# A change to a kernel

A Trainium2 kernel in Tile. Each change is traced through the code before it is run; then its result is given, and at the end why.

## The inputs

From the reference program:

~~~python
kernel_name = 'mk_hybrid_d1_jaxref_r4_47b1bc'
~~~

The reference program's inputs, by name, type and shape:

~~~text
L0_attn_a_x: float32 [16, 1024, 256]
L0_attn_a_Wqkv: float32 [256, 768]
L0_attn_a_Wproj: float32 [256, 256]
L0_attn_b_in_proj_w: float32 [1024, 256]
L0_attn_b_conv_w: float32 [512, 4]
L0_attn_b_conv_b: float32 [512]
L0_attn_b_x_proj_w: float32 [48, 512]
L0_attn_b_dt_proj_w: float32 [512, 16]
L0_attn_b_dt_proj_b: float32 [512]
L0_attn_b_A_log: float32 [512, 16]
L0_attn_b_D: float32 [512]
L0_attn_b_out_proj_w: float32 [256, 512]
L0_attn_b_mlp_w1: float32 [1024, 256]
L0_attn_b_mlp_w2: float32 [256, 1024]
L0_ffn_weight: float32 [256, 256]
L0_ffn_bias: float32 [256]
~~~

## The kernel

This version passes the check below. Parts that the changes do not touch are left out, as marked.

~~~python
import heapq
from contextlib import ExitStack
import numpy as np
import concourse.bass as bass
import concourse.tile as tile
from concourse import mybir
from concourse._compat import with_exitstack
F32 = mybir.dt.float32
BF16 = mybir.dt.bfloat16
F32R = mybir.dt.float32r
I32 = mybir.dt.int32
AF = mybir.ActivationFunctionType
ALU = mybir.AluOpType
AX = mybir.AxisListType
B, T, C = 16, 1024, 256
P = 128
NT = T // P
KC = C // P
NH, DH = 16, 16
HT = T // 2
HNT = NT // 2
DI, DS, DR, DCONV = 512, 16, 16, 4
ND = DI // P
NF = 4 * C // P
VW = DH + 1
VPAD = NH * VW + 16
LN_EPS = 1e-5
RMS_EPS = 1.1920929e-07
EXP_BITS = 0x7F800000
MASKED = -(2.0**126)
MAGIC = 1.5 * 2.0**21
@with_exitstack
def block_kernel(ctx: ExitStack, tc: tile.TileContext, a, out: bass.AP):
    PSUM = bass.MemoryType.PSUM
    wp = ctx.enter_context(tc.tile_pool(name="buffers", bufs=1))
    pools = {
        "sbuf": wp,
        "dram": ctx.enter_context(tc.tile_pool(name="dram", bufs=1, space=bass.MemoryType.DRAM)),
        "psum": ctx.enter_context(tc.tile_pool(name="psum", bufs=1, space=PSUM)),
    }
    ctx.enter_context(tc.manual_schedule())
    raw = tc.nc
    g = Graph(raw, pools)
    nc = g
    def ps_tile():
        return g.tile([P, 512], "ps", 4, "psum", as_needed=True)
    def w4_tile(tag="w4"):
        return g.tile([P, 2, HT + 4], tag, W4)[:, :, 0:HT]
    def t2_tile(tag):
        return g.tile([P, 2, C], tag, BUFS[tag])
    def dram(shape, tag, bufs=6):
        return g.tile(shape, tag, bufs, "dram")
    def load(name, shape, view, dtype=F32):
        t = wp.tile(shape, dtype, tag=name, name=name)
        raw.sync.dma_start(out=t, in_=view)
        return t
    ident = load("ident", [P, P], a["c_ident"])
    g.slots_of("a2", [P, 2, C], bufs=BUFS["a2"])
    g.slots_of("o2", [P, 2, C], bufs=BUFS["o2"])
    cmask = g.slots["a2"].aps[0][:, 0, 0:P]
    raw.sync.dma_start(out=cmask, in_=a["c_mask"])
    ident_h = wp.tile([P, P], BF16, tag="ident_h", name="ident_h")
    raw.vector.tensor_copy(ident_h, ident)
    mask_h = wp.tile([P, P], BF16, tag="mask_h", name="mask_h")
    raw.vector.tensor_copy(mask_h, cmask)
    masked_h = wp.tile([P, P], BF16, tag="masked_h", name="masked_h")
    raw.vector.memset(masked_h, MASKED)
    neghalf = wp.tile([P, NT], F32, tag="neghalf", name="neghalf")
    raw.vector.memset(neghalf, -0.5)
    qkv_v = a["Wqkv"].rearrange("(c p) n -> p c n", p=P)
    wqk = load("wqk", [P, KC, 2 * C], qkv_v[:, :, 0 : 2 * C])
    raw.vector.tensor_scalar_mul(wqk[:, :, 0:C], wqk[:, :, 0:C], 0.25)
    wv = load("wv", [P, KC, C], qkv_v[:, :, 2 * C :])
    wproj = load("wproj", [P, KC, C], a["Wproj"].rearrange("(c p) n -> p c n", p=P))
    xpw = load("xpw", [P, ND, DR + 2 * DS], a["xp_wT"].rearrange("(c p) n -> p c n", p=P))
    dtw = load("dtw", [DR, DI], a["dt_wT"])
    outw = load("outw", [P, ND, C], a["out_wT"].rearrange("(c p) n -> p c n", p=P))
    w1 = load("w1", [P, KC, 4 * C], a["w1T"].rearrange("(c p) n -> p c n", p=P))
    w2 = load("w2", [P, NF, C], a["w2T"].rearrange("(c p) n -> p c n", p=P))
    convw = load("convw", [P, ND, DCONV], a["conv_w"].rearrange("(c p) k -> p c k", p=P))
    convb = load("convb", [P, ND], a["conv_bT"])
    for t in (outw, w2, convw, convb):
        raw.vector.tensor_scalar_mul(t, t, 0.5)
    dtb = load("dtb", [P, ND], a["dt_bT"])
    dskip = load("dskip", [P, ND], a["DT"])
    amat = load("amat", [P, ND * DS], a["A_log"])
    ysel = load("ysel", [P, 2, 32], a["c_ysel"])
    raw.scalar.activation(amat, amat, AF.Exp)
    raw.vector.tensor_scalar_mul(amat, amat, -1.0)
    bias = wp.tile([P, C], F32R, tag="bias", name="bias")
    ones = wp.tile([P, P], F32R, tag="ones", name="ones")
    braw = g.slots["o2"].aps[0]
    raw.sync.dma_start(out=braw[:, 0], in_=a["bias"].partition_broadcast(P))
    raw.vector.memset(bias.bitcast(F32), 0.0)
    raw.vector.memset(ones.bitcast(F32), 0.0)
    for p0 in (0, 32):
        raw.vector.memset(ones[p0 : p0 + 1].bitcast(F32), 1.0)
    raw.vector.tensor_copy(braw[:, 1].bitcast(F32R), braw[:, 0])
    raw.vector.tensor_copy(bias[0:1], braw[0:1, 1])
    raw.vector.tensor_tensor(
        out=bias[32:33], in0=braw[32:33, 0], in1=braw[32:33, 1], op=ALU.subtract
    )
    vaug = wp.tile([P, BUFS["vaug"], VPAD], F32, tag="vaug", name="vaug")
    raw.vector.memset(vaug, 0.0)
    raw.vector.memset(vaug[:, :, 0 : NH * VW].rearrange("p t (h d) -> p t h d", d=VW)[:, :, :, DH : DH + 1], 1.0)
    g.preset("vaug", [vaug[:, i] for i in range(BUFS["vaug"])])
    conv_carry = wp.tile([P, 4, 2, DCONV - 1], F32, tag="conv_carry", name="conv_carry")
    g.preset("conv_carry", [conv_carry[:, i] for i in range(4)])
    h_carry = wp.tile([P, BUFS["carry"], 2], F32, tag="h_carry", name="h_carry")
    g.preset("carry", [h_carry[:, i] for i in range(BUFS["carry"])])
    has = []
    for i in range(BUFS["ha"]):
        t = wp.tile([P, 2, HT + 1], F32, tag=f"ha{i}", name=f"ha{i}")
        raw.gpsimd.memset(t[:, :, 0:1], 0.0)
        has.append(t)
    g.preset("ha", has)
    for rows, n, tag in ((2, HT, "qt"), (2, HT, "kt"), (2, HT // 2, "dk")):
        made = []
        for i in range(BUFS[tag]):
            t = wp.tile([P, rows, n], F32R, tag=f"{tag}{i}", name=f"{tag}{i}")
            raw.gpsimd.memset(t[NR:P].bitcast(F32), 0.0)
            if tag == "kt":
                raw.gpsimd.memset(t[SH : SH + 2].bitcast(F32), 1.0)
            made.append(t)
        g.preset(tag, made)
    fold = load("fold", [P, 64], a["c_fold"])
    zeros = wp.tile([P, 32], F32, tag="zeros", name="zeros")
    raw.vector.memset(zeros, 0.0)
    def small(shape, tag, name):
        return g.tile(shape, f"{tag}_{name}", 2)
    def rstd_of(src, n, name):
        r = small([P, n], "rstd", name)
        nc.gpsimd.tensor_tensor(out=r, in0=src, in1=neghalf[:, 0:n], op=ALU.pow)
        return r
    def layernorm(x, dst, name):
        n = x.shape[1]
        st = small([P, n, 6], "st", name)
        mv = small([P, n, 2], "mv", name)
        with g.group():
            for i in range(n):
                nc.vector.bn_stats(out=st[:, i, :], in_=x[:, i, :])
                nc.vector.bn_aggr(out=mv[:, i, :], in_=st[:, i, :])
            ve = small([P, n], "ve", name)
            nc.vector.tensor_scalar_add(ve, mv[:, :, 1], LN_EPS)
        rs = rstd_of(ve, n, name)
        shift = small([P, n], "sh", name)
        nc.vector.scalar_tensor_tensor(shift, mv[:, :, 0], -1.0, rs, ALU.mult, ALU.mult)
        for i in range(n):
            nc.scalar.activation(
                dst[:, i, :], x[:, i, :], AF.Identity, bias=shift[:, i : i + 1], scale=rs[:, i : i + 1]
            )
        return mv[:, :, 1], rs
    def rmsnorm(x, dst, name):
        n = x.shape[1]
        ss = small([P, n], "ss", name)
        for i in range(n):
            nc.scalar.activation(dst[:, i, :], x[:, i, :], AF.Square, accum_out=ss[:, i : i + 1])
        nc.vector.tensor_scalar(ss, ss, 1.0 / C, RMS_EPS, ALU.mult, ALU.add)
        rs = rstd_of(ss, n, name)
        for i in range(n):
            nc.scalar.mul(dst[:, i, :], x[:, i, :], rs[:, i : i + 1])
    def transpose_into(dst, src):
        ps = ps_tile().rearrange("p (c t) -> p c t", c=KC)
        with g.group():
            for c in range(KC):
                for i in range(2):
                    nc.tensor.transpose(ps[:, c, i * P : (i + 1) * P], src[:, i, c * P : (c + 1) * P], ident)
        nc.scalar.copy(dst, ps)
    def linear(dst, lhs, nk, w, biased=False):
        ps = ps_tile().rearrange("p (t c) -> p t c", c=C)
        with g.group():
            for i in range(2):
                for k in range(nk):
# ... lines 174 to 180 left out
                if biased:
                    nc.tensor.matmul(ps[:, i, :], lhsT=ones, rhs=bias, start=False, stop=True)
        nc.vector.tensor_tensor(out=dst, in0=dst, in1=ps, op=ALU.add)
    def hid_tile():
        return g.tile([P, 2, HT], "hid", BUFS["hid"], as_needed=True)
    def quantize(src, dst, name):
        nb = 2 * C // 32
        shp = [P, nb, 32]
        srcb, dstb = (v.rearrange("p t (k e) -> p (t k) e", e=32) for v in (src, dst))
        amax = small([P, nb], "amax", name)
        inv = small([P, nb], "inv", name)
        with g.group():
            nc.vector.tensor_reduce(
                out=amax, in_=srcb, axis=AX.X, op=ALU.max, apply_absolute_value=True
            )
            nc.vector.tensor_scalar(amax, amax, 1.0 / 7.5, 1e-30, ALU.mult, ALU.max)
            nc.vector.reciprocal(out=inv, in_=amax)
            nc.vector.tensor_scalar_mul(amax, amax, 0.5)
        both = hid_tile()
        e, t = (both[:, i].rearrange("p (k e) -> p k e", e=32) for i in range(2))
        r = dstb
        nc.gpsimd.tensor_tensor(
            out=r, in0=srcb, in1=inv.unsqueeze(2).to_broadcast(shp), op=ALU.mult
        )
        with g.group():
            nc.vector.tensor_single_scalar(e.bitcast(I32), r.bitcast(I32), EXP_BITS, ALU.bitwise_and)
            nc.vector.tensor_single_scalar(e, e, 1.0, ALU.max)
            nc.vector.tensor_single_scalar(t.bitcast(I32), e.bitcast(I32), EXP_BITS, ALU.bitwise_xor)
        nc.gpsimd.tensor_tensor(out=r, in0=r, in1=t, op=ALU.mult)
        with g.group():
            nc.vector.tensor_scalar(t, r, MAGIC, MAGIC, ALU.add, ALU.subtract)
            nc.vector.tensor_scalar(r, r, MAGIC + 0.25, MAGIC + 0.25, ALU.add, ALU.subtract)
            nc.vector.tensor_tensor(out=t, in0=t, in1=r, op=ALU.min)
        nc.gpsimd.tensor_tensor(out=t, in0=t, in1=e, op=ALU.mult)
        nc.gpsimd.tensor_tensor(
            out=dstb, in0=t, in1=amax.unsqueeze(2).to_broadcast(shp), op=ALU.mult
        )
    g.stage = -1
    wd = g.tile([P, KC, C], "wd")
    wraw = t2_tile("c2")
    nc.sync.dma_start(out=wraw, in_=a["weight"].rearrange("(c p) n -> p c n", p=P))
    quantize(wraw, wraw, "w")
    transpose_into(wd, wraw)
    wd.made.constant = True
    def feed_forward(x, name, tag):
        h = t2_tile(tag)
        layernorm(x, h, f"f{name}")
        quantize(h, h, name)
        hT = hid_tile()[:, 0].rearrange("p (c t) -> p c t", c=KC)
        transpose_into(hT, h)
        linear(x, [hT[:, c] for c in range(KC)], KC, wd, biased=True)
    keys, queries, heads, pairs, turned, values = {}, {}, {}, {}, {}, {}
    xds, vds, zxds, dds, bcds, ygs, shifted, carries, conv_carries = {}, {}, {}, {}, {}, {}, {}, {}, {}
    def tokens(ap, m, i0):
        b, f = divmod(m, 2)
        t0 = f * HT + i0 * P
        return ap[b, t0 : t0 + 2 * P].rearrange("(t p) c -> p t c", p=P)
    def stage_a(m):
        f = m % 2
        hT = g.tile([P, KC, HT], "hT", 1)
# ... lines 241 to 243 left out
        for i0 in range(0, HNT, 2):
# ... lines 245 to 249 left out
            rope = g.tile([P, 2, 2 * P], "rope", 1)
            nc.sync.dma_start(out=rope, in_=a["c_rope"][:, :, f * HT + t0 : f * HT + t1])
            cs, sn = (rope[:, w : w + 1, :].to_broadcast([P, 2, 2 * P]) for w in range(2))
            for ch in range(2):
                ps = ps_tile().rearrange("p (w t) -> p w t", w=2)
                with g.group():
                    for w in range(2):
                        o = (1 - w) * C + ch * P
# ... lines 258 to 265 left out
                tsd, twd, rotd = (g.tile([P, 5 * P], "rot", BUFS["rot"]) for _ in "swc")
                ts, tw, rot = (t[:, 0 : 4 * P].rearrange("p (w t) -> p w t", w=2) for t in (tsd, twd, rotd))
                nc.vector.tensor_tensor(out=ts, in0=ps, in1=sn, op=ALU.mult)
                nc.vector.tensor_tensor(out=rot, in0=ps, in1=cs, op=ALU.mult)
                tsv = ts.rearrange("(i w) k t -> i w k t", w=2)
                twv = tw.rearrange("(i w) k t -> i w k t", w=2)
                for k in range(2):
                    nc.sync.dma_start(out=twv[:, k], in_=tsv[:, 1 - k])
                nc.gpsimd.tensor_tensor(out=rot, in0=rot, in1=tw, op=ALU.add)
                nc.gpsimd.tensor_tensor(
                    out=rotd[:, 4 * P :], in0=rotd[:, P : 2 * P], in1=rotd[:, 0:P], op=ALU.subtract
                )
                hi, lo = tsd, twd
                nc.scalar.copy(hi.bitcast(F32R), rotd)
                nc.gpsimd.tensor_tensor(out=lo.bitcast(F32R), in0=rotd, in1=hi, op=ALU.subtract)
                for dst, o, c0, c1 in ((kd, 0, t0, t1), (qd, 2 * P, t0, t1), (ed, 4 * P, t0 // 2, t1 // 2)):
                    for part, r in ((hi, 0), (lo, 1)):
# ... lines 283 to 289 left out
    def stage_m(m):
        f = m % 2
        qd = queries.pop(m)
        for p in range(NH // 2):
            q = g.tile([P, 2, HT], "qt")
            k = [g.tile([P, 2, HT], "kt") for _ in range(f + 1)]
            dk = [g.tile([P, 2, HT // 2], "dk") for _ in range(f + 1)]
# ... lines 297 to 302 left out
            for e in range(f + 1):
                for w, (src, t) in enumerate(zip(keys[m - f + e], (k[e], dk[e]))):
                    nc.sync.dma_start(
                        out=t[0:NR].rearrange("p j t -> p (j t)").bitcast(F32),
                        in_=src[:, :, hd].rearrange("r d j t -> (r d) (j t)").unsqueeze(1).to_broadcast(
                            [2 * DH, 2, 2 * HT // (w + 1)]
                        ),
                    )
            mx = g.tile([P, 2, HNT], "mx", 2)
            for i in range(HNT):
                n = (f * HNT + i) // 2 + 1
                nj = 2 if n <= 2 else 1
                for j0 in range(0, 2, nj):
                    tiles = []
                    over = g.tile([P, 512], "over", BUFS["over"])
                    over = over[:, 0 : nj * n * P].rearrange("p (j k) -> p j k", j=nj)
                    for which in (1, 0):
                        ps = ps_tile()[:, 0 : nj * n * P].rearrange("p (j k) -> p j k", j=nj)
                        tiles.append(ps)
                        hides = which or i % 2 == 0
                        with g.group():
                            for j in range(nj):
                                for e in range((n - 1) // 2 + 1):
                                    c0, c1 = 2 * e, min(2 * e + 2, n)
                                    o = slice(c0 * P, c1 * P)
                                    if which:
                                        rhs = dk[e][0:SH, j0 + j, 0 : (c1 - c0) * P]
                                    else:
                                        rhs = k[e][0:SH, j0 + j].rearrange("r (c w t) -> r c w t", w=2, t=P)
                                        rhs = rhs[:, 0 : c1 - c0, 0]
# ... lines 333 to 340 left out
                                    if not stop:
                                        nc.tensor.matmul(
                                            ps[:, j, (n - 1) * P : n * P],
                                            lhsT=ident_h,
                                            rhs=masked_h if which and i % 2 == 0 else mask_h,
                                            start=False,
                                            stop=True,
# ... lines 348 to 350 left out
                    for j in range(nj):
                        nc.vector.tensor_tensor_reduce(
                            out=over[:, j],
                            in0=tiles[1][:, j],
                            in1=over[:, j],
                            scale=-1.0,
                            scalar=3.0e38,
                            op0=ALU.add,
                            op1=ALU.min,
                            accum_out=mx[:, j0 + j, i : i + 1],
                        )
            mxs = g.tile([P, 2, 2 * HNT], "mxs", 2)
            mxv = mx.rearrange("p j i -> p (j i)")
            with g.group():
                nc.vector.tensor_copy(mxs[:, 0, :].bitcast(F32R), mxv)
                nc.vector.tensor_tensor(out=mxs[:, 1, :].bitcast(F32R), in0=mxv, in1=mxs[:, 0, :], op=ALU.subtract)
            ps = ps_tile()[0 : 4 * HNT, 0:P]
            nc.tensor.transpose(ps, mxs.rearrange("p w j -> p (w j)"), ident)
            mr = g.tile([4 * HNT, P], "mr", 2, dtype=F32R)
            nc.scalar.copy(mr, ps)
            nc.sync.dma_start(out=q[SH : SH + 2].bitcast(F32), in_=mr.bitcast(F32))
            pairs[m, p] = q, k
    def stage_e(m):
        f = m % 2
        hT = turned.pop(m)
        for i0 in range(0, HNT, 2):
            ps = ps_tile().rearrange("p (t c) -> p t c", c=C)
            with g.group():
                for i in range(2):
                    for c in range(KC):
# ... lines 381 to 387 left out
            for i in range(2):
                va = values[f * HNT + i0 + i] = g.tile([P, VPAD], "vaug")
                nc.scalar.copy(
                    va[:, 0 : NH * VW].rearrange("p (h d) -> p h d", d=VW)[:, :, 0:DH],
                    ps[:, i].rearrange("p (h d) -> p h d", d=DH),
# ... lines 393 to 395 left out
        for p in range(NH // 2):
            q, k = pairs.pop((m, p))
            if p % (NH // 2 // KC) == 0:
                y = g.tile([P, HNT, P], "y_s", BUFS["y_s"])
                heads[m].append(y)
            av = g.tile([P, HT], "av", 1, "psum")
            for kc0 in range(0, nk, 2):
                parts = []
                for kc in (kc0, kc0 + 1):
# ... lines 405 to 407 left out
                    pt = g.tile([P, 2, HT], "pt", BUFS["pt"])
                    nj = 2 if n <= HT // 2 else 1
                    for j0 in range(0, 2, nj):
                        ps = ps_tile()[:, 0 : nj * n].rearrange("p (j t) -> p j t", j=nj)
                        with g.group():
                            for j in range(nj):
                                nc.tensor.matmul(
# ... lines 415 to 425 left out
                    parts.append((kc, n, pt))
                with g.group():
                    for o, (kc, n, pt) in enumerate(parts):
                        for j in range(2):
                            hd = (2 * p + j) * VW
# ... lines 431 to 442 left out
            yu = g.tile([P, HT], "yu", 1)
            nc.scalar.copy(yu, av)
            yt = g.tile([P, HT], "av", 1, "psum")
            yt = yt[:, 0 : HNT * 64].rearrange("p (t h r) -> p t h r", t=HNT, h=2)
            with g.group():
                for i in range(HNT):
                    nc.tensor.matmul(
# ... lines 450 to 455 left out
            rd = g.tile([P, HNT, 2], "rd", 2)
            with g.group():
                nc.vector.reciprocal(out=rd, in_=yt[:, :, :, DH])
                nc.vector.tensor_tensor(
                    out=y[:, :, 32 * p % P : 32 * p % P + 32].rearrange("p t (h d) -> p t h d", d=DH),
                    in0=yt[:, :, :, 0:DH],
                    in1=rd.unsqueeze(3).to_broadcast([P, HNT, 2, DH]),
                    op=ALU.mult,
                )
    def stage_p(m):
        xds[m] = dram([2, P, 2, C], "xd", 8)
        yT = g.tile([P, KC, HT], "yT", 1)
        for c, y in enumerate(heads.pop(m)):
            ps = ps_tile()
            with g.group():
                for i in range(HNT):
                    nc.tensor.transpose(ps[:, i * P : (i + 1) * P], y[:, i], ident)
            nc.scalar.copy(yT[:, c], ps)
        for i0 in range(0, HNT, 2):
            x = t2_tile("p2")
# ... lines 476 to 478 left out
            nc.sync.dma_start(out=xds[m][i0 // 2], in_=x)
    def stage_b(m):
        f = m % 2
        vds[m] = dram([2, P, 2, C], "vd", 8)
        rT = g.tile([P, KC, HT], "rT", 1)
        for i0 in range(0, HNT, 2):
            x, v = t2_tile("b2"), t2_tile("b2")
            nc.sync.dma_start(out=x, in_=xds[m][i0 // 2])
            var, rs = layernorm(x, v, "m")
            nc.sync.dma_start(out=vds[m][i0 // 2], in_=v)
            ms = small([P, 2], "ms", "m")
            with g.group():
                nc.vector.tensor_tensor(out=ms, in0=var, in1=rs, op=ALU.mult)
                nc.vector.tensor_tensor(out=ms, in0=ms, in1=rs, op=ALU.mult)
                nc.vector.tensor_scalar_add(ms, ms, RMS_EPS)
            rs = rstd_of(ms, 2, "mr")
            for i in range(2):
                nc.scalar.mul(x[:, i, :], v[:, i, :], rs[:, i : i + 1])
            transpose_into(rT[:, :, i0 * P : (i0 + 2) * P], x)
        def inner(w, d):
            ps = ps_tile()
            with g.group():
                for c in range(KC):
                    nc.tensor.matmul(
                        ps,
                        lhsT=inw[:, c, d * P : (d + 1) * P],
                        rhs=rT[:, c, :],
                        start=(c == 0),
                        stop=(c == KC - 1),
                    )
            return ps
# ... lines 510 to 512 left out
        zxd = zxds[m] = dram([ND, P, 2, HT], "zxd", 8)
        for d0 in range(0, ND, 2):
            zs = w4_tile()
            for d in range(2):
                ps = inner(1, d0 + d)
                nc.scalar.activation(zs[:, d, :], ps, AF.Tanh, scale=0.5)
                nc.vector.scalar_tensor_tensor(zs[:, d, :], zs[:, d, :], 1.0, ps, ALU.add, ALU.mult)
            nc.sync.dma_start(out=zxd[d0 : d0 + 2, :, 0].rearrange("d p t -> p d t"), in_=zs)
        inw = w4_tile()
        nc.sync.dma_start(out=inw, in_=inwv[:, :, 0:DI])
        nx = DR + 2 * DS
        xdbl = g.tile([nx, HT], "xdbl", 1)
        for d0 in range(0, ND, 2):
            pad = g.tile([P, 2, HT + 4], "w4")
            if f == 0:
                nc.vector.memset(pad[:, :, 0 : DCONV - 1], 0.0)
            else:
                nc.vector.tensor_copy(pad[:, :, 0 : DCONV - 1], conv_carries.pop(d0))
            for d in range(2):
                nc.scalar.copy(pad[:, d, DCONV - 1 : DCONV - 1 + HT], inner(0, d0 + d))
            if f == 0:
                carry = conv_carries[d0] = g.tile([P, 2, DCONV - 1], "conv_carry")
                nc.vector.tensor_copy(carry, pad[:, :, HT : HT + DCONV - 1])
            acc = w4_tile()
            for d in range(2):
                nc.scalar.activation(
                    acc[:, d, :],
                    pad[:, d, 0:HT],
                    AF.Identity,
                    bias=convb[:, d0 + d : d0 + d + 1],
                    scale=convw[:, d0 + d, 0:1],
                )
                for k in range(1, DCONV):
                    nc.vector.scalar_tensor_tensor(
                        acc[:, d, :],
                        pad[:, d, k : k + HT],
                        convw[:, d0 + d, k : k + 1],
                        acc[:, d, :],
                        ALU.mult,
                        ALU.add,
                    )
            half = w4_tile()
            nc.scalar.activation(half, acc, AF.Tanh)
            nc.vector.scalar_tensor_tensor(acc, half, 1.0, acc, ALU.add, ALU.mult)
            nc.sync.dma_start(out=zxd[d0 : d0 + 2, :, 1].rearrange("d p t -> p d t"), in_=acc)
            ps = ps_tile()[0:nx, :]
            with g.group():
                for d in range(2):
                    nc.tensor.matmul(
                        ps, lhsT=xpw[:, d0 + d, :], rhs=acc[:, d, :], start=(d == 0), stop=(d == 1)
                    )
            if d0 == 0:
                nc.scalar.copy(xdbl, ps)
            else:
                nc.vector.tensor_tensor(out=xdbl, in0=xdbl, in1=ps, op=ALU.add)
        bcds[m] = dram([2, DS, HT], "bcd", 6)
        nc.sync.dma_start(out=bcds[m].rearrange("w s t -> (w s) t"), in_=xdbl[DR:nx, :])
        dd = dds[m] = dram([2, ND, P, HT], "dd", 6)
        for d0 in range(0, ND, 2):
            dt, en = w4_tile(), w4_tile()
            for d in range(2):
                ps = ps_tile()
                nc.tensor.matmul(
                    ps,
                    lhsT=dtw[:, (d0 + d) * P : (d0 + d + 1) * P],
                    rhs=xdbl[0:DR, :],
                    start=True,
                    stop=True,
                )
                bcol = dtb[:, d0 + d : d0 + d + 1]
                nc.scalar.activation(dt[:, d, :], ps, AF.Relu, bias=bcol)
                nc.scalar.activation(en[:, d, :], ps, AF.Abs, bias=bcol)
            nc.scalar.activation(en, en, AF.Exp, scale=-1.0)
            ln = w4_tile()
            nc.scalar.activation(ln, en, AF.Ln, bias=1.0)
            nc.gpsimd.tensor_tensor(out=dt, in0=dt, in1=ln, op=ALU.add)
            nc.vector.tensor_scalar(ln, en, 1.0, 1.0, ALU.add, ALU.subtract)
            nc.gpsimd.tensor_tensor(out=en, in0=en, in1=ln, op=ALU.subtract)
            nc.gpsimd.tensor_tensor(out=dt, in0=dt, in1=en, op=ALU.add)
            xl = w4_tile()
            nc.sync.dma_start(out=xl, in_=zxd[d0 : d0 + 2, :, 1].rearrange("d p t -> p d t"))
            nc.gpsimd.tensor_tensor(out=xl, in0=dt, in1=xl, op=ALU.mult)
            for w, src in enumerate((dt, xl)):
                nc.sync.dma_start(out=dd[w, d0 : d0 + 2].rearrange("d p t -> p d t"), in_=src)
    def stage_s(m):
        f = m % 2
        dd = dds.pop(m)
        ygs[m] = []
        bcs = []
        for o in range(2):
            bc = g.tile([P, HT], "bc", 2)
            ct = g.tile([P, HT], "ct", 1)
            for w, t in enumerate((bc, ct)):
                nc.sync.dma_start(
                    out=t, in_=bcds[m][w, 8 * o : 8 * o + 8].unsqueeze(0).to_broadcast([P // 8, 8, HT])
                )
            cc = g.tile([P, HT], "cc", 2, "psum")
            nc.scalar.copy(cc, ct)
            bcs.append([t.unsqueeze(1).to_broadcast([P, 2, HT]) for t in (bc, cc)])
        for d in range(ND):
            yp = g.tile([P, HT], "y", 1, "psum")
            for w in range(2):
                for r in range(2):
                    dts_, xls_ = (g.tile([P, 2, HT], "dx", BUFS["dx"]) for _ in range(2))
                    for src, t in enumerate((dts_, xls_)):
                        for j in range(2):
                            c0 = 64 * w + 32 * j + 16 * r
                            nc.sync.dma_start(
                                out=t[:, j, :],
                                in_=dd[src, d, c0 : c0 + 16].unsqueeze(1).to_broadcast([16, 8, HT]),
                            )
                    for o in range(2):
                        bb, cb = bcs[o]
                        ha = g.tile([P, 2, HT + 1], "ha")
                        hb = g.tile([P, 2, HT + 1], "hb", BUFS["hb"])
# ... lines 628 to 632 left out
                        if f == 0:
                            nc.gpsimd.memset(hb[:, :, 0:1], 0.0)
                        else:
                            nc.gpsimd.tensor_copy(hb[:, :, 0:1], carries.pop((d, w, r, o)).unsqueeze(2))
                        nc.gpsimd.tensor_tensor(out=hb[:, :, 1:], in0=xls_, in1=bb, op=ALU.mult)
                        hf = hb.rearrange("p j t -> p (j t)")
                        nc.vector.tensor_tensor_scan(
                            hf, ha.rearrange("p j t -> p (j t)"), hf, 0.0, ALU.mult, ALU.add
                        )
                        if f == 0:
                            carry = carries[d, w, r, o] = g.tile([P, 2], "carry")
                            nc.gpsimd.tensor_copy(carry.unsqueeze(2), hb[:, :, HT : HT + 1])
                        nc.vector.tensor_tensor(out=ha[:, :, 1:], in0=hb[:, :, 1:], in1=cb, op=ALU.mult)
                        with g.group():
                            for j in range(2):
                                q = 2 * w + j
# ... lines 649 to 655 left out
            z = g.tile([P, HT], "z", 1)
            nc.sync.dma_start(out=z, in_=zxds[m][d, :, 0])
            yg = g.tile([P, HT], f"yg{d}", 1)
            nc.sync.dma_start(out=yg, in_=zxds[m][d, :, 1])
            ygs[m].append(yg)
            nc.vector.scalar_tensor_tensor(yg, yg, dskip[:, d : d + 1], yp, ALU.mult, ALU.add)
            nc.gpsimd.tensor_tensor(out=yg, in0=yg, in1=z, op=ALU.mult)
    def stage_o(m):
        yg = ygs.pop(m)
        r2T = g.tile([P, KC, HT], "r2T", 1)
        for i0 in range(0, HNT, 2):
# ... lines 667 to 669 left out
            linear(v, [y[:, i0 * P : (i0 + 2) * P] for y in yg], ND, outw)
            nc.gpsimd.tensor_tensor(out=x, in0=x, in1=v, op=ALU.add)
            nc.sync.dma_start(out=vds[m][i0 // 2], in_=x)
            rmsnorm(v, x, "l")
# ... lines 674 to 720 left out
NR = 4 * DH
SH = 96
BUFS = {"kt": 4, "qt": 2, "dk": 2, "over": 2, "pt": 2, "ha": 2, "hb": 3, "dx": 3, "a2": 1, "p2": 2, "y_s": 2, "b2": 2,
        "o2": 2, "c2": 2, "rot": 3, "hid": 1, "vaug": 8, "carry": 40}
W4 = 3
OFFSETS = (0.0, 0.9, 1.3, 0.8, 2.6, 3.5, 4.1, 4.9)
LEAD = 0.3
URGENT = 0.05
ENGINES = {"tensor": "PE", "vector": "DVE", "scalar": "ACT", "gpsimd": "POOL", "sync": "SP"}
class Slots:
    def __init__(self, name, aps, as_needed=False):
        self.name, self.aps, self.as_needed = name, aps, as_needed
        self.free = list(range(len(aps)))[::-1]
        self.turns, self.taken, self.waiting = {}, {}, []
class Made:
    def __init__(self, slots):
        self.slots, self.turn, self.at = slots, None, None
        self.touched, self.users, self.constant = [], {}, False
        base = slots.aps[0]
        self.row = base.ap[0][0] if base.space != bass.MemoryType.DRAM else None
        self.offset = base.offset
class View:
    def __init__(self, made, ap, steps=()):
        self.made, self.ap, self.steps = made, ap, steps
        self.shape, self.dtype = ap.shape, ap.dtype
    def _step(self, name, *args, **kw):
        return View(self.made, getattr(self.ap, name)(*args, **kw), self.steps + ((name, args, kw),))
    def __getitem__(self, key):
        return self._step("__getitem__", key)
    def rearrange(self, text, **kw):
        return self._step("rearrange", text, **kw)
    def bitcast(self, dtype):
        return self._step("bitcast", dtype)
    def unsqueeze(self, axis):
        return self._step("unsqueeze", axis)
    def to_broadcast(self, shape):
        return self._step("to_broadcast", shape)
    def found(self):
        ap = self.made.slots.aps[self.made.at]
        for name, args, kw in self.steps:
            ap = getattr(ap, name)(*args, **kw)
        return ap
    def box(self):
        row, at = self.made.row, self.ap.offset - self.made.offset
        p0, c0 = divmod(at, row) if row else (0, at)
        p1, c1 = p0 + 1, c0 + 1
        for step, n in self.ap.ap:
            if row and step >= row:
                p1 += step // row * (n - 1)
            else:
                c1 += step * (n - 1)
        return p0, p1, c0, c1
class Node:
    def __init__(self, engine, stage):
        self.engine, self.stage = engine, stage
        self.calls, self.before, self.takes, self.uses = [], set(), [], []
        self.cost = self.extra = 0.0
        self.mode, self.quarters = None, {}
def _free(ap):
    n = 1
    for k in ap.shape[1:]:
        n *= k
    return n
class Graph:
    def __init__(self, nc, pools):
        self.nc, self.pools, self.nodes, self.slots = nc, pools, [], {}
        self.stage, self.open = None, None
        for name, engine in ENGINES.items():
            setattr(self, name, _Engine(self, name, engine))
    def slots_of(self, tag, shape, dtype=F32, bufs=1, space="sbuf", as_needed=False):
        if tag not in self.slots:
            aps = [self.pools[space].tile(shape, dtype, tag=f"{tag}{i}", name=f"{tag}{i}") for i in range(bufs)]
            self.slots[tag] = Slots(tag, aps, as_needed)
        return self.slots[tag]
    def tile(self, shape, tag, bufs=1, space="sbuf", dtype=F32, as_needed=False):
        slots = self.slots_of(tag, shape, dtype, bufs, space, as_needed)
        v = View(Made(slots), slots.aps[0])
        assert list(v.shape) == list(shape), (tag, v.shape, shape)
        return v
    def preset(self, tag, aps, as_needed=False):
        self.slots[tag] = Slots(tag, aps, as_needed)
    def group(self):
        return _Group(self)
    def add(self, name, engine, method, args, kw):
        node = self.open
        if node is None or node.engine not in (None, engine):
# ... lines 807 to 881 left out
    def run(self):
# ... lines 883 to 926 left out
        while len(order) < len(self.nodes):
            for e in engines:
                heap = ready[e]
                while not busy[e] and heap:
# ... lines 931 to 935 left out
                    for t in n.reserve:
                        if t.at is None:
                            t.at = t.slots.free.pop(0)
                            t.slots.taken[t.line] = t.slots.taken.get(t.line, 0) + 1
                            for w in t.slots.waiting:
# ... lines 941 to 952 left out
                    if e == "SP":
                        heapq.heappush(events, (now + took, count, n, "issued"))
                        lane = max(lane, now + took) + n.extra
                        heapq.heappush(events, (lane + DMA_LATENCY, count, n, "landed"))
                    else:
                        heapq.heappush(events, (now + took, count, n, "done"))
                        heapq.heappush(events, (now + took + n.extra + HOP, count, n, "landed"))
# ... lines 960 to 970 left out
    def emit(self, order):
        for n in order:
            for name, method, args, kw in n.calls:
                args = [v.found() if isinstance(v, View) else v for v in args]
                kw = {k: v.found() if isinstance(v, View) else v for k, v in kw.items()}
                getattr(getattr(self.nc, name), method)(*args, **kw)
class _Engine:
    def __init__(self, graph, name, engine):
        self.graph, self.name, self.engine = graph, name, engine
    def __getattr__(self, method):
        def record(*args, **kw):
            self.graph.add(self.name, self.engine, method, args, kw)
        return record
class _Group:
    def __init__(self, graph):
        self.graph = graph
    def __enter__(self):
        self.graph.open = Node(None, self.graph.stage)
    def __exit__(self, *_):
        self.graph.open = None
HOP = 0.05
DMA_LATENCY = 1.9
PE_LATENCY = 0.2
MODE = {"PE": 0.1, "ACT": 1.28}
CLOCK = 1.15
def _cost(node, method, args, kw, outs, ins):
    out = outs[0]
    n = max([_free(v) for v in (*outs[:1], *ins) if v is not None])
    e = node.engine
    psum = any(v.made.slots.name in ("ps", "av", "y", "cc") for v in (*ins, *outs) if isinstance(v, View))
    if e == "PE":
        node.extra = PE_LATENCY
        if method == "transpose":
            c = 0.11
        else:
            n, dtype = _free(kw["rhs"]), kw["rhs"].dtype
            node.mode = kw["lhsT"].shape[-1] == 32
            if node.mode:
                at = out.box()[0]
                node.quarters[at] = node.quarters.get(at, 0.0) + 0.00172 * n
                c = max(0.0, max(node.quarters.values()) - node.cost / CLOCK)
            elif dtype == F32:
                c = max(0.00086 * n, 0.11) * 2
            elif dtype == F32R:
                c = max(0.00044 * n + 0.03, 0.14)
            else:
                c = 0.07
        c *= CLOCK
    elif e == "DVE":
        if method == "tensor_tensor_scan":
            c = 0.16 + 0.00222 * n
        elif method == "tensor_tensor_reduce":
            c = 0.24 + 0.00088 * n
        elif method in ("tensor_tensor", "scalar_tensor_tensor", "tensor_reduce", "bn_stats"):
            c = 0.16 + (0.00104 if psum else 0.00117) * n
        else:
            c = 0.2 + 0.00055 * n
        if n <= 32:
            c = 0.24
    elif e == "ACT":
        pointers = sum(isinstance(kw.get(k), (View, bass.AP)) for k in ("scale", "bias"))
        c = 0.17 + 0.00083 * n + (0 if psum else 0.04) + 0.06 * pointers
        func = kw.get("func", args[2] if method == "activation" and len(args) > 2 else None)
        if func == AF.Ln:
            node.mode = "ln"
        elif func in (AF.Exp, AF.Tanh):
            node.mode = "exp"
    elif e == "POOL":
        c = 0.22 + 0.0027 * n if method == "tensor_tensor" else 0.5
        if n <= 8:
            c = 1.0 if method == "tensor_tensor" else 0.1 if method == "memset" else 0.6
    else:
        c = 0.56
        node.extra = out.ap.nbytes() / 3.6e5 if isinstance(out, View) else out.nbytes() / 3.6e5
    node.cost += c
def _constants():
    d = np.arange(P)
    ident = np.eye(P, dtype=np.float32)
    mask = np.where(d[None, :] > d[:, None], MASKED, 0.0).astype(np.float32)
    inv_freq = np.float32(1.0) / np.power(np.float32(10000.0), np.arange(0, DH, 2, dtype=np.float32) / np.float32(DH))
    freqs = np.arange(T, dtype=np.float32)[:, None] * inv_freq.astype(np.float32)[None, :]
    cos, sin = np.repeat(np.cos(freqs), 2, axis=-1), np.repeat(np.sin(freqs), 2, axis=-1)
    sign = np.where(np.arange(DH) % 2 == 0, 1.0, -1.0).astype(np.float32)
    rope = np.tile(np.stack([cos.T, sin.T * sign[:, None]], axis=1), (P // DH, 1, 1)).astype(np.float32)
# ... lines 1055 to 1060 left out
def kernel(**inputs):
# ... lines 1062 to 1066 left out
    arrays = {
# ... lines 1068 to 1081 left out
        "weight": g["L0_ffn_weight"],
        "bias": g["L0_ffn_bias"],
        **_constants(),
    }
    arrays = {k: np.ascontiguousarray(v) for k, v in arrays.items()}
    nc = _bacc.Bacc("TRN2", target_bir_lowering=False, num_devices=1)
    aps = {
        k: nc.dram_tensor(f"in_{k}", v.shape, mybir.dt.from_np(v.dtype), kind="ExternalInput").ap()
        for k, v in arrays.items()
    }
    out = nc.dram_tensor("out", (B, T, C), F32, kind="ExternalOutput").ap()
    with _tile.TileContext(nc, schedule_with_timeline_sim=True) as tc:
        block_kernel(tc, aps, out)
    r = _run(nc, [{f"in_{k}": v for k, v in arrays.items()}], core_ids=[0])
    return r.results[0]["out"]
~~~

## The check

Each version is built for the chip and then run in the instruction-level simulator with its race detector on. The run must end, and the outputs must be finite and agree with the reference within bounds. A version can fail by a data race, a semaphore race, a deadlock, NaN or inf, wrong values, a read of memory that it has not written, or a refusal by the build. The simulator fills memory that was never written with NaN and refuses most reads of bytes that still belong to an earlier tile. Tile gives a tile its slot at its first write; tiles of one tag take their slots in the order in which the code first writes them, while other ready work may be reordered; a deadlock over slots is found when the kernel is built. The race detector takes semaphore waits and drains, with what follows from them, as order. Queue order serves between TensorE's matmuls and transposes, except in the row-tile case below; on another engine it does not order a compute instruction's write after an earlier compute instruction's read, whatever the distance. It also counts as data races, when nothing orders them, two engines on one PSUM bank and 32-partition quadrant, reads included; two matmuls from different row tiles of one tiling mode into one bank and quadrant; and two Pool instructions in which different Q7 cores both read or both write the same 16 partitions, the cores being counted from each operand's start partition. A wait on an engine's compute instruction covers its earlier compute instructions. Most reads of SBUF or PSUM bytes last written under another tensor's name are refused, padding included.

## Change 1, to the kernel above

~~~diff
--- before.py
+++ after.py
@@ -67,6 +67,9 @@
     raw.vector.memset(masked_h, MASKED)
     neghalf = wp.tile([P, NT], F32, tag="neghalf", name="neghalf")
     raw.vector.memset(neghalf, -0.5)
+    magic = wp.tile([P, 2], F32, tag="magic", name="magic")
+    for i in range(2):
+        raw.vector.memset(magic[:, i : i + 1], MAGIC + 0.25 * i)
     qkv_v = a["Wqkv"].rearrange("(c p) n -> p c n", p=P)
     wqk = load("wqk", [P, KC, 2 * C], qkv_v[:, :, 0 : 2 * C])
     raw.vector.tensor_scalar_mul(wqk[:, :, 0:C], wqk[:, :, 0:C], 0.25)
@@ -128,9 +131,11 @@
     raw.vector.memset(zeros, 0.0)
     def small(shape, tag, name):
         return g.tile(shape, f"{tag}_{name}", 2)
-    def rstd_of(src, n, name):
+    def rstd_of(src, n, eps, name):
         r = small([P, n], "rstd", name)
-        nc.gpsimd.tensor_tensor(out=r, in0=src, in1=neghalf[:, 0:n], op=ALU.pow)
+        with g.group():
+            nc.gpsimd.tensor_scalar_add(r, src, eps)
+            nc.gpsimd.tensor_tensor(out=r, in0=r, in1=neghalf[:, 0:n], op=ALU.pow)
         return r
     def layernorm(x, dst, name):
         n = x.shape[1]
@@ -140,11 +145,9 @@
             for i in range(n):
                 nc.vector.bn_stats(out=st[:, i, :], in_=x[:, i, :])
                 nc.vector.bn_aggr(out=mv[:, i, :], in_=st[:, i, :])
-            ve = small([P, n], "ve", name)
-            nc.vector.tensor_scalar_add(ve, mv[:, :, 1], LN_EPS)
-        rs = rstd_of(ve, n, name)
+        rs = rstd_of(mv[:, :, 1], n, LN_EPS, name)
         shift = small([P, n], "sh", name)
-        nc.vector.scalar_tensor_tensor(shift, mv[:, :, 0], -1.0, rs, ALU.mult, ALU.mult)
+        nc.gpsimd.scalar_tensor_tensor(shift, mv[:, :, 0], -1.0, rs, ALU.mult, ALU.mult)
         for i in range(n):
             nc.scalar.activation(
                 dst[:, i, :], x[:, i, :], AF.Identity, bias=shift[:, i : i + 1], scale=rs[:, i : i + 1]
@@ -155,8 +158,8 @@
         ss = small([P, n], "ss", name)
         for i in range(n):
             nc.scalar.activation(dst[:, i, :], x[:, i, :], AF.Square, accum_out=ss[:, i : i + 1])
-        nc.vector.tensor_scalar(ss, ss, 1.0 / C, RMS_EPS, ALU.mult, ALU.add)
-        rs = rstd_of(ss, n, name)
+        nc.gpsimd.tensor_scalar_mul(ss, ss, 1.0 / C)
+        rs = rstd_of(ss, n, RMS_EPS, name)
         for i in range(n):
             nc.scalar.mul(dst[:, i, :], x[:, i, :], rs[:, i : i + 1])
     def transpose_into(dst, src):
@@ -195,7 +198,7 @@
             )
             nc.vector.tensor_scalar(amax, amax, 1.0 / 7.5, 1e-30, ALU.mult, ALU.max)
             nc.vector.reciprocal(out=inv, in_=amax)
-            nc.vector.tensor_scalar_mul(amax, amax, 0.5)
+        nc.scalar.mul(amax, amax, 0.5)
         both = hid_tile()
         e, t = (both[:, i].rearrange("p (k e) -> p k e", e=32) for i in range(2))
         r = dstb
@@ -207,11 +210,11 @@
             nc.vector.tensor_single_scalar(e, e, 1.0, ALU.max)
             nc.vector.tensor_single_scalar(t.bitcast(I32), e.bitcast(I32), EXP_BITS, ALU.bitwise_xor)
         nc.gpsimd.tensor_tensor(out=r, in0=r, in1=t, op=ALU.mult)
+        for i, v in enumerate((t, r)):
+            nc.scalar.activation(v, r, AF.Identity, bias=magic[:, i : i + 1])
         with g.group():
-            nc.vector.tensor_scalar(t, r, MAGIC, MAGIC, ALU.add, ALU.subtract)
-            nc.vector.tensor_scalar(r, r, MAGIC + 0.25, MAGIC + 0.25, ALU.add, ALU.subtract)
-            nc.vector.tensor_tensor(out=t, in0=t, in1=r, op=ALU.min)
-        nc.gpsimd.tensor_tensor(out=t, in0=t, in1=e, op=ALU.mult)
+            nc.vector.scalar_tensor_tensor(r, r, -0.25, t, ALU.add, ALU.min)
+            nc.vector.scalar_tensor_tensor(t, r, -MAGIC, e, ALU.add, ALU.mult)
         nc.gpsimd.tensor_tensor(
             out=dstb, in0=t, in1=amax.unsqueeze(2).to_broadcast(shp), op=ALU.mult
         )
@@ -361,9 +364,8 @@
                         )
             mxs = g.tile([P, 2, 2 * HNT], "mxs", 2)
             mxv = mx.rearrange("p j i -> p (j i)")
-            with g.group():
-                nc.vector.tensor_copy(mxs[:, 0, :].bitcast(F32R), mxv)
-                nc.vector.tensor_tensor(out=mxs[:, 1, :].bitcast(F32R), in0=mxv, in1=mxs[:, 0, :], op=ALU.subtract)
+            nc.scalar.copy(mxs[:, 0, :].bitcast(F32R), mxv)
+            nc.vector.tensor_tensor(out=mxs[:, 1, :].bitcast(F32R), in0=mxv, in1=mxs[:, 0, :], op=ALU.subtract)
             ps = ps_tile()[0 : 4 * HNT, 0:P]
             nc.tensor.transpose(ps, mxs.rearrange("p w j -> p (w j)"), ident)
             mr = g.tile([4 * HNT, P], "mr", 2, dtype=F32R)
@@ -488,10 +490,9 @@
             nc.sync.dma_start(out=vds[m][i0 // 2], in_=v)
             ms = small([P, 2], "ms", "m")
             with g.group():
-                nc.vector.tensor_tensor(out=ms, in0=var, in1=rs, op=ALU.mult)
-                nc.vector.tensor_tensor(out=ms, in0=ms, in1=rs, op=ALU.mult)
-                nc.vector.tensor_scalar_add(ms, ms, RMS_EPS)
-            rs = rstd_of(ms, 2, "mr")
+                nc.gpsimd.tensor_tensor(out=ms, in0=var, in1=rs, op=ALU.mult)
+                nc.gpsimd.tensor_tensor(out=ms, in0=ms, in1=rs, op=ALU.mult)
+            rs = rstd_of(ms, 2, RMS_EPS, "mr")
             for i in range(2):
                 nc.scalar.mul(x[:, i, :], v[:, i, :], rs[:, i : i + 1])
             transpose_into(rT[:, :, i0 * P : (i0 + 2) * P], x)
@@ -525,14 +526,14 @@
         for d0 in range(0, ND, 2):
             pad = g.tile([P, 2, HT + 4], "w4")
             if f == 0:
-                nc.vector.memset(pad[:, :, 0 : DCONV - 1], 0.0)
+                nc.gpsimd.memset(pad[:, :, 0 : DCONV - 1], 0.0)
             else:
-                nc.vector.tensor_copy(pad[:, :, 0 : DCONV - 1], conv_carries.pop(d0))
+                nc.scalar.copy(pad[:, :, 0 : DCONV - 1], conv_carries.pop(d0))
             for d in range(2):
                 nc.scalar.copy(pad[:, d, DCONV - 1 : DCONV - 1 + HT], inner(0, d0 + d))
             if f == 0:
                 carry = conv_carries[d0] = g.tile([P, 2, DCONV - 1], "conv_carry")
-                nc.vector.tensor_copy(carry, pad[:, :, HT : HT + DCONV - 1])
+                nc.scalar.copy(carry, pad[:, :, HT : HT + DCONV - 1])
             acc = w4_tile()
             for d in range(2):
                 nc.scalar.activation(
@@ -584,11 +585,11 @@
                 nc.scalar.activation(en[:, d, :], ps, AF.Abs, bias=bcol)
             nc.scalar.activation(en, en, AF.Exp, scale=-1.0)
             ln = w4_tile()
-            nc.scalar.activation(ln, en, AF.Ln, bias=1.0)
+            nc.scalar.activation(ln, en, AF.Identity, bias=1.0)
+            nc.vector.scalar_tensor_tensor(en, ln, -1.0, en, ALU.add, ALU.subtract)
+            nc.scalar.activation(ln, ln, AF.Ln)
             nc.gpsimd.tensor_tensor(out=dt, in0=dt, in1=ln, op=ALU.add)
-            nc.vector.tensor_scalar(ln, en, 1.0, 1.0, ALU.add, ALU.subtract)
-            nc.gpsimd.tensor_tensor(out=en, in0=en, in1=ln, op=ALU.subtract)
-            nc.gpsimd.tensor_tensor(out=dt, in0=dt, in1=en, op=ALU.add)
+            nc.gpsimd.tensor_tensor(out=dt, in0=dt, in1=en, op=ALU.subtract)
             xl = w4_tile()
             nc.sync.dma_start(out=xl, in_=zxd[d0 : d0 + 2, :, 1].rearrange("d p t -> p d t"))
             nc.gpsimd.tensor_tensor(out=xl, in0=dt, in1=xl, op=ALU.mult)
@@ -1018,15 +1019,15 @@
         c *= CLOCK
     elif e == "DVE":
         if method == "tensor_tensor_scan":
-            c = 0.16 + 0.00222 * n
+            c = 0.16 + 0.0025 * n
         elif method == "tensor_tensor_reduce":
             c = 0.24 + 0.00088 * n
         elif method in ("tensor_tensor", "scalar_tensor_tensor", "tensor_reduce", "bn_stats"):
-            c = 0.16 + (0.00104 if psum else 0.00117) * n
+            c = 0.16 + (0.00104 if psum else 0.00125) * n
         else:
-            c = 0.2 + 0.00055 * n
+            c = 0.5 + 0.0005 * n
         if n <= 32:
-            c = 0.24
+            c = 0.2 if method == "tensor_tensor" or psum else 0.5
     elif e == "ACT":
         pointers = sum(isinstance(kw.get(k), (View, bass.AP)) for k in ("scale", "bias"))
         c = 0.17 + 0.00083 * n + (0 if psum else 0.04) + 0.06 * pointers
@@ -1036,9 +1037,9 @@
         elif func in (AF.Exp, AF.Tanh):
             node.mode = "exp"
     elif e == "POOL":
-        c = 0.22 + 0.0027 * n if method == "tensor_tensor" else 0.5
+        c = 0.22 + 0.0025 * n if method == "tensor_tensor" else 0.5
         if n <= 8:
-            c = 1.0 if method == "tensor_tensor" else 0.1 if method == "memset" else 0.6
+            c = 0.9 if method == "tensor_scalar" else 0.1 if method == "memset" else 0.6
     else:
         c = 0.56
         node.extra = out.ap.nbytes() / 3.6e5 if isinstance(out, View) else out.nbytes() / 3.6e5
~~~

### Trace

1. Hunks, in order.
   - `magic`, [P, 2] F32 in `wp`, with two one-column DVE memsets.
   - `rstd_of` takes `eps`; the Pool group becomes add, then pow, in tile `r`.
   - `layernorm` drops tag `ve_*`; the source is `mv[:, :, 1]` and `shift` moves to Pool `scalar_tensor_tensor`.
   - `rmsnorm` scales `ss` on Pool.
   - `quantize` moves `amax * 0.5` to ACT. Rounding becomes two ACT adds and two DVE fused operations.
   - `mxs[:, 0]` is written by ACT.
   - `stage_b` computes `ms` on Pool. `pad` and `conv_carry` edges move to Pool and ACT.
   - The softplus correction is rewritten in the `w4` tiles.
   - Cost constants change.

2. `magic`. `raw.vector.memset(magic[:, i : i + 1], MAGIC + 0.25 * i)` runs for i = 0 and 1, so columns 0 and 1 are both written on all 128 partitions, under the name `magic`. MAGIC is 3145728, between 2^21 and 2^22, where fp32 spacing is 0.25, so 3145728.25 is exact. Readers are `bias=magic[:, i : i + 1]`, a raw AP as `bcol` is. The row is 8 bytes, and the `ve_*` slots go away. Space does not grow in a way that matters.

3. `rstd_of` callers. Printed calls are `rstd_of(mv[:, :, 1], n, LN_EPS, name)`, `rstd_of(ss, n, RMS_EPS, name)` and `rstd_of(ms, 2, RMS_EPS, "mr")`. All have four arguments. Part of the file is left out, so a further caller cannot be excluded, but none is printed. Inside, `tensor_scalar_add(r, src, eps)` writes all n columns and the pow reads `r` with `neghalf[:, 0:n]`, written at the start. Is the pair ordered on Pool? It is an ordinary access of one tile, and Tile tracks read-after-write and emits the semaphores. Every operand starts at partition 0, so core k keeps partitions 16k to 16k+15 in both instructions. No cross-core sharing arises.

4. Groups. Could an engine change fall inside an open group? `rs = rstd_of(...)` is dedented after the DVE group in `layernorm`; in `stage_b` it follows the Pool group; `nc.scalar.mul(amax, amax, 0.5)` is dedented too. Each group has one engine.

5. `layernorm` values. For n = 2, `mv[:, 0, 1]` and `mv[:, 1, 1]` are written by the two `bn_aggr` calls before Pool reads them. r = (var + 1e-5)^-0.5, as before. `shift` = (mean * -1) * rs, unchanged. Is Pool legal for `scalar_tensor_tensor`? Operands are `small` tiles in SBUF, so the rule that GpSimd cannot touch PSUM is met. The Trainium skill does not say whether this opcode form exists on Pool; it names the tensor-tensor form there only. Nothing printed refuses it, and it stays the largest unknown.

6. `rmsnorm`. `accum_out=ss[:, i : i + 1]` fills both columns, Pool multiplies by 1/256, and `rstd_of` adds RMS_EPS. The same value results. In `stage_b`, ms = var * rs * rs, then RMS_EPS is added in `rstd_of`; `rstd_m` and `rstd_mr` are separate tags, so the source and the new result do not share slots.

7. `amax` in `quantize`. The DVE group reads `amax` in `reciprocal` before ACT overwrites it. The write on ACT follows in program order with a tracked write-after-read. The last Pool multiply reads halved `amax`. Pool's first multiply reads `inv`, which ACT does not touch. This is closed by `nc.vector.reciprocal(out=inv, in_=amax)` coming earlier.

8. Rounding. The trips are i = 0: v = t, t = fl(r + MAGIC); i = 1: v = r, r = fl(r + MAGIC + 0.25). Does the first destroy the input of the second? It writes `t` only, which is `both[:, 1]`, while `r` is `dstb`. Old `t` was last read by Pool's `r * t`, a tracked dependence. Then DVE gives r = min(r - 0.25, t). Subtracting 0.25 is exact on that grid, so both candidates carry offset MAGIC. Subtracting MAGIC is exact as well, and min commutes with the common offset.
   Sample: r = 0.125. The first sum ties to the even multiple, MAGIC, giving 0; the second is MAGIC + 0.375, a tie between +0.25 (odd) and +0.5 (even), giving +0.5, less 0.25 = 0.25. The minimum is 0; the old code gives min(0, 0.25) = 0. They agree.
   The Trainium skill's ScalarE page states that scale and bias are applied as one fused multiply-add with a single rounding, and identity has a 1 ULP fit budget. With scale 1 the sum is the rounded add. A one-step deviation of Identity at this magnitude would matter, but the stated affine gives exactly the grid value and nothing shows such a deviation in the simulator.

9. The last fused step is `t = (r - MAGIC) * e`, replacing the Pool product by `e`. `e` is still `both[:, 0]`, with no overwrite between. In-place `r` is elementwise with equal patterns. The final Pool line reads `t` and `amax`.

10. `mxs`. `nc.scalar.copy(mxs[:, 0, :].bitcast(F32R), mxv)` rounds on write, like `nc.scalar.copy(hi.bitcast(F32R), rotd)`. The DVE subtract reads row 0 afterwards and writes row 1. The transpose reads 16 columns, all written: 2 rows of 2*HNT = 8.

11. Convolution edges. For f = 0 Pool zeros columns 0 to 2, ACT fills 3 to 514, and `carry` takes 512 to 514, all written. For f = 1 ACT copies the popped `conv_carry`, written at f = 0 for d0 = 0 and 2. DVE and ACT taps read up to column 3 + 511 = 514. No unwritten column is read. The memset is SBUF and legal on Pool.

12. Softplus. ACT writes ln = fl(1 + en); DVE writes en' = (ln - 1) - en; ACT writes ln = log(ln). Then dt + ln - en' = dt + ln + (en - (ln - 1)), the old correction with the sign carried by `subtract`. Is `in0=dt, in1=en, op=ALU.subtract` the right order? Yes, dt minus en'. `bias=1.0` was already used with Ln. Does ACT overwrite `ln` before DVE reads it? The Ln write is a later write-after-read across engines on one tile, hence waited for.

13. `w4` slots. W4 = 3 holds dt, en, ln; `xl` is the fourth. Last uses are ln at Pool's first add and en at the subtract, both before the line that reads `xl`. Neither needs `xl`, so a slot becomes free. The hid slot's holder similarly ends with the final multiply. The reservation code in `run` is partly left out; the printed dependences contain no cycle.

14. Cost edits alter order only: `c` is set on every branch, and `psum` is defined before use. PSUM tile counts and matmul flags do not change. Moved operations have no PSUM operand on Pool.

15. Forecast. Values, written ranges and cross-engine orders all close. The riskiest new access is Pool `scalar_tensor_tensor` on `shift`; its operands are SBUF tiles made by `small`, which closes the memory question though not the opcode one. A build refusal there is the main alternative, then rounding through Identity. A pass is expected.

Verdict before the run: it passes the check (chance of passing: 71 in 100).

### Result

The version was refused by the build.

~~~text
ValueError: I-345: Engine Pool is invalid for TensorScalarPtr instruction. Must be DVE. A scalar_tensor_tensor runs only on the Vector engine (DVE), and the compiler refuses the program. Use nc.vector.scalar_tensor_tensor
  line 1095, in kernel: block_kernel(tc, aps, out)
  line 721, in block_kernel: g.emit(order)
  line 977, in emit: getattr(getattr(self.nc, name), method)(*args, **kw)
~~~

## Trying a fix

Step 5 raised the opcode question and left it open; I-345 settles it. The TensorScalarPtr instruction is invalid on Engine Pool and must be on DVE. The only printed call of that form on Pool is `nc.gpsimd.scalar_tensor_tensor(shift, mv[:, :, 0], -1.0, rs, ALU.mult, ALU.mult)` in `layernorm`, moved there by the change. Line 977 in `emit` is where the recorded call reaches the builder; lines 721 and 1095 only lead to it. Every other printed `scalar_tensor_tensor` is already on `nc.vector`. The repair has to supply an engine that accepts this form, so this one line returns to DVE. Splitting it into two Pool instructions would also do, but adds an instruction where the message names a direct replacement.

~~~diff
--- before.py
+++ after.py
@@ -148,5 +148,5 @@
         rs = rstd_of(mv[:, :, 1], n, LN_EPS, name)
         shift = small([P, n], "sh", name)
-        nc.gpsimd.scalar_tensor_tensor(shift, mv[:, :, 0], -1.0, rs, ALU.mult, ALU.mult)
+        nc.vector.scalar_tensor_tensor(shift, mv[:, :, 0], -1.0, rs, ALU.mult, ALU.mult)
         for i in range(n):
             nc.scalar.activation(
~~~

The refused form no longer reaches Pool, and `shift` keeps its value. DVE waits for Pool's `rs`, as in the passing kernel, and no tile or slot count changes. The build stopped during `emit`, so a later refusal, such as another moved Pool form, may still be hidden, as may a wrong value from rounding through Identity or a slot order changed by the new costs. The printed arithmetic and dependences close, so a pass is likely. Chance of passing: 82 in 100.

The patched version passed the check.

The run confirms that with `shift` computed on DVE the whole kernel builds and passes, though the patched version was not run on a chip. The patch cures the fault for the check. It gives up one part of the change, the move of `shift` to Pool; the other hunks stay and passed together, none tested alone. No other printed call needs mending.

## Why change 1 failed

The build decides which engine may issue an instruction form, apart from where its operands lie; for `scalar_tensor_tensor` that rule comes from the refusal itself. Before the change every printed call of this form went through `nc.vector`, so `emit` never asked Pool for it here. Operand shapes, memory and values play no part.

On a chip. The build refuses this version, so no program exists and nothing reaches a chip.

The trace in hindsight. Step 5 went wrong. It quoted the right operation, found its operands in SBUF, and went on with "Nothing printed refuses it". It kept legal memory and legal opcode apart, but let the open opcode question pass. Its remark that the Trainium skill names only the tensor-tensor form for Pool was also false: the page "GPSIMD Engine Reference" names `memset`, `tensor_copy`, `tensor_reduce` and `iota` there too. Step 15 named a build refusal there as the main alternative but forecast a pass.

The printed code gave a hint, not a proof: every `scalar_tensor_tensor` printed in the kernel before the change is issued by `nc.vector`, while its printed Pool compute calls are `tensor_tensor`, `tensor_copy` and `memset`. The change made this the only printed Pool use of that form. The rule itself had to be known.

Step 9 says that the final Pool line reads `t` and `amax`, which holds. Step 13 does not prove that slots suffice, since the reservation code is partly left out; the patched version keeps those lines and built. Step 8's rounding through Identity is likewise borne out by that pass only for the simulator, within the check's bounds.

To carry over. When a change moves an operation to Pool, check that the instruction form itself is allowed on that engine, apart from whether its operands lie in SBUF; `scalar_tensor_tensor` is refused there and must stay on the Vector engine.
